# A change to a kernel

A Trainium2 kernel in Tile for eight cores. Each change is traced through the code before it is run; then its result is given, and at the end why.

## The inputs

From the reference program:

~~~python
kernel_name = 'mk_cond_resid_d2_seqx_r4_eee6aa'
~~~

The reference program's inputs, by name, type and shape, before any split over the cores:

~~~text
x: bfloat16 [8, 512, 256]
cond_8: bfloat16 [8, 8]
L0_cond_skill_gate: bfloat16 [8, 256, 1024]
L0_cond_skill_up: bfloat16 [8, 256, 1024]
L0_cond_skill_down: bfloat16 [8, 1024, 256]
L0_cond_shared_gate: bfloat16 [256, 1024]
L0_cond_shared_up: bfloat16 [256, 1024]
L0_cond_shared_down: bfloat16 [1024, 256]
L1_cond_W_base: bfloat16 [256, 256]
L1_cond_b_base: bfloat16 [256]
L1_cond_As: bfloat16 [8, 16, 256]
L1_cond_Bs: bfloat16 [8, 256, 16]
~~~

## The kernel

This version passes the check below.

~~~python
import concourse.bass as bass
import concourse.tile as tile
from concourse import mybir
from concourse.libnrt import (
    PhysicalAddress,
    get_dma_mask_from_physical,
    logical_to_physical_core_id,
)
BF16 = mybir.dt.bfloat16
F32 = mybir.dt.float32
U32 = mybir.dt.uint32
ACT = mybir.ActivationFunctionType
ALU = mybir.AluOpType
ENG = mybir.EngineType
P = 128
T = 512
H = 256
I = 1024
NI = I // P
CHUNKS = [(0, 128, 4), (128, 128, 4), (256, 112, 4), (368, 96, 4), (464, 48, 8)]
def input_shard_spec():
    mesh = ("core_a", "core_b", "hbm")
    return {"x": (mesh, None, None), "cond_8": (mesh, None)}
def body(nc, tc, cp, wp, pp, osb, ins):
    x, cond = ins["x"], ins["cond_8"]
    sk = [ins["L0_cond_skill_gate"], ins["L0_cond_skill_up"], ins["L0_cond_skill_down"]]
    sh = [ins["L0_cond_shared_gate"], ins["L0_cond_shared_up"], ins["L0_cond_shared_down"]]
    w_base, b_base = ins["L1_cond_W_base"], ins["L1_cond_b_base"]
    As, Bs = ins["L1_cond_As"], ins["L1_cond_Bs"]
    xn = [cp.tile([P, 2, H], BF16, name=f"xn{h}") for h in range(2)]
    xv = x[0].rearrange("(h q p) c -> h p q c", p=P, q=2)
    sw = [
        cp.tile([P, 2, I], BF16, name="swg"),
        cp.tile([P, 2, I], BF16, name="swu"),
        cp.tile([P, NI, H], BF16, name="swd"),
    ]
    condb = cp.tile([P, 8], BF16, name="condb")
    sv = [sh[j].rearrange("(k p) i -> p k i", p=P) for j in range(2)]
    sv.append(sh[2].rearrange("(k p) h -> p k h", p=P))
    def load_s(j, a, b):
        if j < 2:
            nc.sync.dma_start(out=sw[j][:, :, a * P : b * P], in_=sv[j][:, :, a * P : b * P])
        else:
            nc.sync.dma_start(out=sw[j][:, a:b, :], in_=sv[j][:, a:b, :])
    nc.sync.dma_start(out=xn[0][:], in_=xv[0])
    load_s(0, 0, 2)
    load_s(1, 0, 2)
    nc.sync.dma_start(out=xn[1][:], in_=xv[1])
    load_s(0, 2, 8)
    load_s(1, 2, 8)
    load_s(2, 0, 2)
    nc.sync.dma_start(out=condb[:], in_=cond[0:1, :].to_broadcast([P, 8]))
    load_s(2, 2, 4)
    load_s(2, 4, 8)
    warm = cp.tile([P, T], BF16, name="warm")
    nc.vector.memset(warm[:], 0.0)
    tiny = cp.tile([P, 1], BF16, name="tiny")
    nc.scalar.activation(out=tiny[:], in_=warm[:, 0:1], func=ACT.Gelu_apprx_tanh)
    ident = cp.tile([P, P], BF16, name="ident")
    nc.gpsimd.memset(ident[:], 0.0)
    nc.gpsimd.affine_select(
        out=ident[:], in_=ident[:], compare_op=ALU.not_equal, fill=1.0,
        base=0, pattern=[[-1, P]], channel_multiplier=1,
    )
    ones = cp.tile([1, P], BF16, name="ones")
    nc.gpsimd.memset(ones[:], 1.0)
    wb = cp.tile([P, 2, H], BF16, name="wb")
    asb = cp.tile([P, H], BF16, name="asb")
    bsb = cp.tile([P, 2, 8, 16], BF16, name="bsb")
    bb = cp.tile([P, H], BF16, name="bb")
    wer = cp.tile([P, 1], BF16, name="wer")
    wps = pp.tile([P, T], F32, name="wps", tag="g")
    def warm_up(n):
        nc.tensor.matmul(wps[:, 0:n], warm[:, 0:P], warm[:, 0:n], start=True, stop=True)
    for n in (512, 512, 512, 512):
        warm_up(n)
    xT = cp.tile([P, 2, T], BF16, name="xT")
    def transpose_x(q):
        src = xn[q // 2][:, q % 2, :]
        tp = [pp.tile([P, P], BF16, name="tp", tag="misc" if ct else "y") for ct in range(2)]
        for ct in range(2):
            nc.tensor.transpose(tp[ct][:], src[:, ct * P : ct * P + P], ident[:])
        nc.vector.tensor_copy(xT[:, 0, q * P : q * P + P], tp[0][:])
        nc.scalar.activation(out=xT[:, 1, q * P : q * P + P], in_=tp[1][:], func=ACT.Copy)
    cf = cp.tile([P, 8], F32, name="cf")
    mx = cp.tile([P, 8], F32, name="mx")
    mi = cp.tile([P, 8], U32, name="mi")
    dif = cp.tile([P, 2], F32, name="dif")
    we = cp.tile([P, 2], F32, name="we")
    def router():
        nc.vector.tensor_copy(cf[:], condb[:])
        nc.vector.max(out=mx[:], in_=cf[:])
        nc.vector.max_index(out=mi[:], in_max=mx[:], in_values=cf[:])
        nc.vector.tensor_tensor(out=dif[:, 0:1], in0=mx[:, 0:1], in1=mx[:, 1:2], op=ALU.subtract)
        nc.vector.tensor_tensor(out=dif[:, 1:2], in0=mx[:, 1:2], in1=mx[:, 0:1], op=ALU.subtract)
    def weights_of_experts():
        nc.scalar.activation(out=we[:], in_=dif[:], func=ACT.Tanh, scale=0.5)
        nc.vector.tensor_scalar(out=we[:], in0=we[:], scalar1=0.5, scalar2=0.5, op0=ALU.mult, op1=ALU.add)
    def misc_loads():
        nc.sync.dma_start(out=wb[:], in_=w_base.rearrange("(k p) c -> p k c", p=P))
        nc.sync.dma_start(out=asb[:], in_=As.rearrange("e r c -> (e r) c"))
        nc.sync.dma_start(out=bb[:], in_=b_base.rearrange("(a o) -> a o", a=1).to_broadcast([P, H]))
        nc.sync.dma_start(
            out=wer[:], in_=cond.rearrange("a (e o) -> (a e) o", o=1).to_broadcast([8, 16])
        )
        for ot in range(2):
            nc.sync.dma_start(
                out=bsb[:, ot, :, :], in_=Bs[:, ot * P : ot * P + P, :].rearrange("e o r -> o e r")
            )
    ew = []
    def load_experts():
        for e in range(2):
            ev = nc.sync.value_load(mi[0:1, e : e + 1], min_val=0, max_val=7)
            tiles = [
                cp.tile([P, 2, I], BF16, name=f"ewg{e}"),
                cp.tile([P, 2, I], BF16, name=f"ewu{e}"),
                cp.tile([P, NI, H], BF16, name=f"ewd{e}"),
            ]
            for j in range(3):
                nc.sync.dma_start(
                    out=tiles[j][:],
                    in_=sk[j][bass.ds(ev, 1), :, :].rearrange("o (k p) i -> p (o k) i", p=P),
                )
            ew.append(tiles)
            if e == 0:
                misc_loads()
    TS = CHUNKS[-1][0]
    x1a = cp.tile([P, 2, TS], F32, name="x1a")
    hs = cp.tile([P, NI, T], BF16, name="hs")
    def mm2(dst, w, it, a, b):
        for k in range(2):
            nc.tensor.matmul(
                dst, w[:, k, it * P : it * P + P], xT[:, k, a:b],
                start=(k == 0), stop=(k == 1), skip_group_check=True,
            )
    def act_mul(g, u, hh):
        ga = wp.tile(list(g.shape), BF16, name="ga", tag="ga")
        nc.scalar.activation(out=ga[:], in_=g[:], func=ACT.Gelu_apprx_tanh)
        nc.vector.tensor_tensor(out=hh, in0=u[:], in1=ga[:], op=ALU.mult)
    def gu(wg, wu, its, t0, tn, scal, split=1):
        g = pp.tile([P, len(its), tn], F32, name="g", tag="g")
        u = pp.tile([P, len(its), tn], F32, name="u", tag="u")
        for n, it in enumerate(its):
            mm2(g[:, n, :], wg, it, t0, t0 + tn)
        for n, it in enumerate(its):
            mm2(u[:, n, :], wu, it, t0, t0 + tn)
        ga = wp.tile(list(g.shape), BF16, name="ga", tag="ga")
        nc.scalar.activation(out=ga[:], in_=g[:], func=ACT.Gelu_apprx_tanh)
        m = len(its) // split
        hh = [wp.tile([P, m, tn], BF16, name="hh", tag=f"hh{s}") for s in range(split)]
        for s in range(split):
            nc.vector.scalar_tensor_tensor(
                out=hh[s][:], in0=u[:, s * m : s * m + m, :], scalar=scal,
                in1=ga[:, s * m : s * m + m, :], op0=ALU.mult, op1=ALU.mult,
            )
        return lambda n: hh[n // m][:, n % m, :]
    def down(wd, its, rhs, dst, first, last, ht_major=False, own_bank=False, start_at=None):
        order = [(n, ht) for n in range(len(its)) for ht in range(2)]
        if ht_major:
            order.sort(key=lambda a: a[1])
        for n, ht in order:
            it = its[n]
            nc.tensor.matmul(
                dst(ht), wd[:, it, ht * P : ht * P + P], rhs(n),
                start=(first and n == 0 and (own_bank or ht == 0)) or (n, ht) == start_at,
                stop=(last and n == len(its) - 1),
                skip_group_check=True,
            )
    msb = cp.tile([P, 2, H], BF16, name="msb")
    bsT = cp.tile([P, H], BF16, name="bsT")
    def prep_a():
        wsc = cp.tile([P, 1], F32, name="wsc")
        nc.vector.tensor_scalar(out=wsc[:], in0=wer[:], scalar1=2.0, scalar2=None, op0=ALU.mult)
        tp = pp.tile([P, H], BF16, name="tpb", tag="y")
        for ot in range(2):
            nc.tensor.transpose(
                tp[:, ot * P : ot * P + P], bsb[:, ot, :, :].rearrange("p e r -> p (e r)"), ident[:]
            )
        nc.vector.tensor_scalar(out=bsT[:], in0=tp[:], scalar1=wsc[:, 0:1], scalar2=None, op0=ALU.mult)
    def prep_b():
        for ct in range(2):
            mp = pp.tile([P, H], F32, name="mp", tag="y")
            nc.tensor.matmul(mp[:], asb[:, ct * P : ct * P + P], bsT[:], start=True, stop=False,
                             skip_group_check=True)
            for ot in range(2):
                nc.tensor.matmul(
                    mp[:, ot * P : ot * P + P], wb[:, ot, ct * P : ct * P + P], ident[:],
                    start=False, stop=(ot == 1), skip_group_check=True,
                )
            o = (1 - ct) * P
            d = ct * P
            nc.vector.tensor_copy(msb[:, ct, o : o + P], mp[:, o : o + P])
            nc.vector.tensor_tensor(
                out=msb[:, ct, d : d + P], in0=mp[:, d : d + P], in1=ident[:], op=ALU.add
            )
    fins = []
    def final(k, t0, tn, y):
        x1 = wp.tile([P, 2, tn], BF16, name="x1", tag="x1")
        nc.vector.tensor_tensor(out=x1[:], in0=y[:], in1=x1a[:, :, t0 : t0 + tn], op=ALU.add)
        def pe():
            fo = pp.tile([P, H], F32, name="fo", tag="misc")
            for ct in range(2):
                nc.tensor.matmul(
                    fo[:tn, :], x1[:, ct, :], msb[:, ct, :], start=(ct == 0), stop=(ct == 1)
                )
            nc.vector.tensor_tensor(out=osb[k][:tn, :], in0=fo[:tn, :], in1=bb[:tn, :], op=ALU.add)
        fins.append(pe)
    pend = []
    def push(fn, depth=1):
        pend.append(fn)
        while len(pend) > depth:
            pend.pop(0)()
    transpose_x(0)
    transpose_x(1)
    g01 = [pp.tile([P, T], F32, name="g", tag="g") for _ in range(2)]
    u01 = [pp.tile([P, T], F32, name="u", tag="u") for _ in range(2)]
    for q in range(2):
        for it in range(2):
            mm2(g01[it][:, q * P : q * P + P], sw[0], it, q * P, q * P + P)
    mm2(u01[0][:, 0:256], sw[1], 0, 0, 256)
    transpose_x(2)
    transpose_x(3)
    mm2(u01[1][:, 0:256], sw[1], 1, 0, 256)
    for it in range(2):
        mm2(g01[it][:, 256:512], sw[0], it, 256, 512)
        mm2(u01[it][:, 256:512], sw[1], it, 256, 512)
        act_mul(g01[it], u01[it], hs[:, it, :])
    router()
    load_experts()
    yacc = [pp.tile([P, TS], F32, name=f"yacc{ht}", tag="y") for ht in range(2)]
    for it in range(NI):
        if it > 1:
            g = pp.tile([P, T], F32, name="g", tag="misc" if it == 2 else "g")
            u = pp.tile([P, T], F32, name="u", tag="misc" if it == 2 else "u")
            mm2(g[:], sw[0], it, 0, T)
            mm2(u[:], sw[1], it, 0, T)
            act_mul(g, u, hs[:, it, :])
        if it == 2:
            weights_of_experts()
        def dn(it=it):
            down(sw[2], [it], lambda n: hs[:, it, 0:TS], lambda ht: yacc[ht][:], it == 0, it == NI - 1,
                 own_bank=True)
            if it == NI - 1:
                for ht in range(2):
                    nc.vector.tensor_tensor(
                        out=x1a[:, ht, :], in0=yacc[ht][:], in1=xT[:, ht, 0:TS], op=ALU.add
                    )
        push(dn, 2 if it < 6 else 1)
    def filler(a, b):
        down(sw[2], list(range(a, b)), lambda n: hs[:, a + n, TS:T], lambda ht: yl[ht][:], False, False)
    n = 0
    nk = len(CHUNKS)
    for k, (t0, tn, per) in enumerate(CHUNKS):
        lastc = k == nk - 1
        if lastc:
            yl = [pp.tile([P, tn], F32, name=f"yl{ht}", tag="y") for ht in range(2)]
            y = None
        else:
            y = pp.tile([P, 2, tn], F32, name="y", tag="misc" if k in (0, 3) else "y")
        for e in range(2):
            for i0 in range(0, NI, per):
                its = list(range(i0, i0 + per))
                first, end = e == 0 and i0 == 0, e == 1 and i0 + per == NI
                hh = gu(ew[e][0], ew[e][1], its, t0, tn, we[:, e : e + 1],
                        split=1)
                n += 1
                if lastc and end:
                    fins.pop(0)()
                def dn(e=e, its=its, hh=hh, y=y, k=k, t0=t0, tn=tn, end=end, first=first, lastc=lastc):
                    if lastc and first:
                        nc.tensor.matmul(yl[1][:], ident[:], xT[:, 1, t0 : t0 + tn],
                                         start=True, stop=False, skip_group_check=True)
                    down(ew[e][2], its, hh,
                         (lambda ht: yl[ht][:]) if lastc else (lambda ht: y[:, ht, :]),
                         first and not lastc, end, ht_major=lastc and end,
                         start_at=(0, 0) if lastc and first else None)
                    if end and not lastc:
                        final(k, t0, tn, y)
                push(dn)
                if n == 2:
                    prep_a()
                if n == 3:
                    prep_b()
                if fins and not lastc and i0 > 0:
                    fins.pop(0)()
    t0, tn, _ = CHUNKS[-1]
    filler(0, NI)
    pend.pop(0)()
    x1 = [wp.tile([P, tn], BF16, name=f"x1l{ht}", tag=f"x1l{ht}") for ht in range(2)]
    nc.vector.tensor_tensor(out=x1[0][:], in0=yl[0][:], in1=xT[:, 0, t0 : t0 + tn], op=ALU.add)
    nc.scalar.activation(out=x1[1][:], in_=yl[1][:], func=ACT.Copy)
    fo = [pp.tile([P, P], F32, name=f"fol{o}", tag="misc") for o in range(2)]
    for o in range(2):
        nc.tensor.matmul(fo[o][:tn, :], ones[:, 0:tn], bb[0:1, o * P : o * P + P], start=True, stop=False,
                         skip_group_check=True)
    for ct in range(2):
        for o in range(2):
            nc.tensor.matmul(
                fo[o][:tn, :], x1[ct][:], msb[:, ct, o * P : o * P + P],
                start=False, stop=(ct == 1), skip_group_check=True,
            )
    nc.vector.tensor_copy(osb[nk - 1][:tn, 0:P], fo[0][:tn, :])
    nc.scalar.activation(out=osb[nk - 1][:tn, P:H], in_=fo[1][:tn, :], func=ACT.Copy)
def kernel(tc, ins, outs):
    nc = tc.nc
    out = outs[0]
    with (
        tc.tile_pool(name="const", bufs=1) as cp,
        tc.tile_pool(name="work", bufs=3) as wp,
        tc.tile_pool(name="ps", bufs=2, space=bass.MemoryType.PSUM) as pp,
    ):
        recv = cp.tile([P, 8, len(CHUNKS), H], BF16, name="recv")
        osb = [cp.tile([P, H], BF16, name=f"osb{k}") for k in range(len(CHUNKS))]
        with tc.collective(
            replica_groups=[list(range(8))], shared_outs=[recv[:]], sems=len(CHUNKS)
        ) as cc:
            with tc.manual_schedule(engines={ENG.PE, ENG.DVE, ENG.Activation}):
                body(nc, tc, cp, wp, pp, osb, ins)
            for arm in tc.SwitchCoreId([ENG.Pool, ENG.SP], n=512):
                node = arm.node_id_4
                rank = arm.logical % 8
                base = arm.logical - rank
                if rank != 0:
                    dst = PhysicalAddress.from_phys(logical_to_physical_core_id(base, node & 1), node_id=node)
                    mask = get_dma_mask_from_physical(arm.pa.phys, dst.phys)
                    for k, (t0, tn, _) in enumerate(CHUNKS):
                        cc.remote_dma(
                            recv[:tn, rank, k, :], osb[k][:tn, :], remote_sem=cc.sems[k],
                            pid=dst.pnc, routing_id=dst.rid, dma_engine_mask=mask,
                        )
                else:
                    tot = 0
                    cc.wait_entry_barrier(synchronizes=[recv[:]])
                    dst = logical_to_physical_core_id(base, node & 1)
                    for r in range(1, 8):
                        src = logical_to_physical_core_id(base + r, node & 1)
                        tot += bin(get_dma_mask_from_physical(src, dst)).count("1")
                    for k, (t0, tn, _) in enumerate(CHUNKS):
                        nc.sync.dma_start(out=out[0, t0 : t0 + tn, :], in_=osb[k][:tn, :])
                        cc.wait_inc(cc.sems[k], tot, acquire=[recv[:, :, k, :]])
                        nc.sync.dma_start(
                            out=out[1:8, t0 : t0 + tn, :].rearrange("b t c -> t b c"),
                            in_=recv[:tn, 1:8, k, :],
                        )
~~~

## The check

Each version is built for the chip and then run in the instruction-level simulator with its race detector on. The run must end, and the outputs must be finite and agree with the reference within bounds. A version can fail by a data race, a semaphore race, a deadlock, NaN or inf, wrong values, a read of memory that it has not written, or a refusal by the build. The simulator fills memory that was never written with NaN and refuses most reads of bytes that still belong to an earlier tile. Tile gives a tile its slot at its first write; tiles of one tag take their slots in the order in which the code first writes them, while other ready work may be reordered; a deadlock over slots is found when the kernel is built.

## Change 1, to the kernel above

~~~diff
--- before.py
+++ after.py
@@ -265,6 +265,7 @@
                         split=1)
                 n += 1
                 if lastc and end:
+                    filler(0, 2)
                     fins.pop(0)()
                 def dn(e=e, its=its, hh=hh, y=y, k=k, t0=t0, tn=tn, end=end, first=first, lastc=lastc):
                     if lastc and first:
@@ -284,7 +285,7 @@
                 if fins and not lastc and i0 > 0:
                     fins.pop(0)()
     t0, tn, _ = CHUNKS[-1]
-    filler(0, NI)
+    filler(2, NI)
     pend.pop(0)()
     x1 = [wp.tile([P, tn], BF16, name=f"x1l{ht}", tag=f"x1l{ht}") for ht in range(2)]
     nc.vector.tensor_tensor(out=x1[0][:], in0=yl[0][:], in1=xT[:, 0, t0 : t0 + tn], op=ALU.add)
~~~

### Trace

1. The diff, hunk by hunk. Hunk 1 adds `filler(0, 2)` under `if lastc and end:`, ahead of `fins.pop(0)()`; it issues four matmuls into `yl[0]` and `yl[1]` (tag "y", two slots, one bank each) from `sw[2]` and `hs[:, 0..1, 464:512]`. Hunk 2 turns `filler(0, NI)` into `filler(2, NI)`: twelve matmuls after the loop instead of sixteen.

2. Names and operands of the early call. `filler` reads `yl` from the enclosing function; `yl = [pp.tile([P, tn], F32, ...)]` is bound when k = 4 begins, and the call happens at k = 4, e = 1, so the name exists. Each output is 128 x 48 fp32, 192 bytes in one bank. `hs[:, 0, :]` and `hs[:, 1, :]` were written over all 512 columns by `act_mul` before the expert loop, and `load_s(2, 0, 2)` fills the two `sw[2]` blocks. Operands are legal and already written.

3. Does the split cover each block once? Before: its 0..7. After: 0..1 early, 2..7 late. In `filler(2, NI)`, the lambda reads `hs[:, a + n, TS:T]` with a = 2 and `down` takes `it = its[n]`, so weight and activation indices match at 2..7. Coverage by index is exact.

4. Where does the early call stand relative to the opening of the two groups? Run `pend` by hand. At k = 3 each trip ends with `push(dn)`, depth 1, leaving one closure. At k = 4, per = 8, so i0 is only 0. Trip e = 0: first = True, end = False; `gu` is issued, then `push` appends dn(4,0) and pops dn(k=3, e=1, i0=4), which calls `final(3, ...)`. Now `pend = [dn(4,0)]`, not yet run.

5. Trip e = 1: first = False, end = True. `gu` is issued, then `filler(0, 2)` runs, then `fins.pop(0)()`, and only then does `push(dn)` run dn(4,0). So the four filler matmuls stand on the PE queue before everything in dn(4,0). PE is in `tc.manual_schedule(engines={ENG.PE, ...})`; moreover both write the same `yl` tiles, and the Trainium skill's page "TensorE: Matmul & The Clock Gate" states that matmuls start and complete in program order.

6. What do the four filler matmuls do? `down(..., False, False)` gives `start=False` on all. The slots of tag "y" previously held the `y` tiles of chunks 1 and 2, `[P, 2, 112]` and `[P, 2, 96]`, whose matmuls wrote columns 0..47 among others. The PSUM page of the Trainium skill says a matmul without the first flag adds where the written bit is set. The four therefore add onto old chunk sums. Whether the simulator counts such an add as a refused read is not shown by the printed lines.

7. What does dn(4,0) do next? It runs `nc.tensor.matmul(yl[1][:], ident[:], xT[:, 1, t0 : t0 + tn], start=True, ...)`, and `start_at=(0, 0)` makes the first down matmul into `yl[0]` a `start=True` as well. Each clears its bank's bits and overwrites all 48 columns in all 128 partitions. The stale sums vanish, and with them the contribution of its 0 and 1 of the shared expert. Nothing re-adds it, since `filler(2, NI)` starts at 2.

8. Could slots deadlock with `yl` first written earlier? The chunk 1 and 2 tiles are last read by the DVE add in `final`, issued during chunks 2 and 3, ahead of this point. `yl[0]` is now written first and `yl[1]` second; both slots are free by then, and `fo` and chunk 3's `y` use tag "misc". No cycle arises.

9. Does the loss reach the output? `x1[0]` and `x1[1]` come from `yl`, then `fo`, `osb[4]`, and rows 464..511 of `out` on every core. Two of eight blocks of the shared down projection are missing, a finite and systematic error of about a quarter of that term's blocks.

10. Weighing. The semaphores, the remote sends and the race picture are untouched. The certain fault is the accumulation issued before its group's start, discarded by both starts in dn(4,0). A refusal of the accumulate over earlier tile bytes is the rival and would come first if the simulator treats it as a read. The forecast is finite wrong values in the last 48 rows.

Verdict before the run: it gives wrong values (chance of passing: 3 in 100).

### Result

The version read memory that it had not written, or went out of bounds.

~~~text
concourse.bass_interp.WorkerFailure: Worker process crashed during simulation: 1 (exit code 1), 2 (exit code 1), 3 (exit code 1), 4 (exit code 1), 5 (exit code 1), 6 (exit code 1), 7 (exit code 1), 8 (exit code 1)
Worker 1 raised RuntimeError: Attempt to read data for psum tensor yl0_844 (id: 70) accessed memory that's potentially conflicting with
- y_463 (line 259, id: 40)
(The other workers' errors are in this exception's `raised`, and on stderr.)
~~~

## Trying a fix

Steps 5 and 6 found this fault. `yl0_844` (id 70) is `yl[0]`, which `filler(0, 2)` accumulates into before `dn(4,0)` starts its group; `y_463` (line 259, id 40) is an earlier chunk's `y` in tag "y". Step 10's rival outcome, the refusal, is what ran.

~~~diff
--- before.py
+++ after.py
@@ -266,4 +266,5 @@
                 n += 1
                 if lastc and end:
+                    pend.pop(0)()
                     filler(0, 2)
                     fins.pop(0)()
~~~

At k = 4, e = 1, `pend` holds only dn(4,0). Running it first opens both `yl` groups; the four early and twelve late matmuls then add each block once. `push(dn)` leaves the last closure for the final `pend.pop(0)()`, so no pop meets an empty list. The new risk is order: dn(4,0) now precedes `fins.pop(0)()`, but its `hh` and both "y" slots depend only on work issued earlier, so a deadlock is unlikely. Chance of passing: 95 in 100.

The patched version passed the check.

The run confirms that with `dn(4,0)` ahead of `filler(0, 2)` the refusal is gone and the values agree; the patched version was not run on a chip. The patch cures the fault. Its price is that the four filler matmuls no longer stand between the last `gu` and `dn(4,0)`, although they still precede `fins.pop(0)()` and the last `down`. All of `dn(4,0)` moves, where only its two starts were needed.

## Why change 1 failed

The PSUM page of the Trainium skill gives the rule: a matmul without the start flag adds where the written bit is set, and an add takes in the old value. The check refuses most reads of an earlier tile's bytes, this add's among them. Before the change, all filler matmuls followed the two starts in `dn(4,0)`. A chip would be harmed differently (not run): those starts would overwrite shared blocks 0 and 1.

The trace in hindsight. Step 6 reached the cause, "The four therefore add onto old chunk sums", then set its outcome aside with "Whether the simulator counts such an add as a refused read is not shown by the printed lines". The check states that the simulator refuses most reads of bytes that still belong to an earlier tile. Step 10 named this as the rival that "would come first" and still ranked the value error above it. The refusal strikes before any output can be compared.

Steps 5 and 7 traced the order and the lost blocks correctly. That loss is a real second fault, masked by the stop, and the patched version does not have it: `dn(4,0)`, with both starts, now runs before the filler.

Step 6 assigned the slots to the chunk 1 and 2 tiles. Only those two `y` tiles carry tag "y", so `y_463` is one of them. The step gave them the wrong shapes: `CHUNKS` has 128 tokens for chunk 1 and 112 for chunk 2, so the tiles are `[P, 2, 128]` and `[P, 2, 112]`. Columns 0..47 are written in both all the same.

Step 9 says "rows 464..511 of `out` on every core", which is also wrong: only the arm of rank 0 stores to `out`, for all eight cores, and the other ranks send `osb[4]` to it.

To carry over. When matmuls are moved ahead in a PSUM accumulation group, check that the first one issued into each tile on a reused slot has the start flag, or that the tile was filled with zeros before it. If neither holds, the written bits there are set and the bytes still belong to an earlier tile, forecast the refused read of those bytes before the wrong values that a later start would cause.
